# A change to a kernel

A Trainium2 kernel in raw Bass. Each change is traced through the code before it is run; then its result is given, and at the end why.

## The inputs

From the reference program:

~~~python
kernel_name = 'mk_gnn_ffn_d2_gnn_r8_08fe4e'
~~~

The reference program's inputs, by name, type and shape:

~~~text
x: float32 [6250, 256]
src: int32 [106250]
dst: int32 [106250]
edge_attr_64: float32 [106250, 64]
edge_weight: float32 [106250]
L0_gnn_W_edge: float32 [64, 256]
L0_gnn_W_rel: float32 [256, 256]
L0_gnn_b_rel: float32 [256]
L0_gnn_W_root: float32 [256, 256]
L0_gnn_gamma: float32 [256]
L0_gnn_beta: float32 [256]
L0_gnn_W_res: float32 [256, 256]
L0_ffn_Wg: float32 [256, 8]
L0_ffn_bg: float32 [8]
L0_ffn_W1: float32 [8, 256, 512]
L0_ffn_b1: float32 [8, 512]
L0_ffn_W2: float32 [8, 512, 256]
L0_ffn_b2: float32 [8, 256]
L1_gnn_W: float32 [256, 256]
L1_gnn_b: float32 [256]
L1_gnn_W1: float32 [256, 256]
L1_gnn_b1: float32 [256]
L1_gnn_W2: float32 [256, 256]
L1_gnn_b2: float32 [256]
L1_ffn_W1: float32 [256, 1024]
L1_ffn_b1: float32 [1024]
L1_ffn_Wg: float32 [1024, 8]
L1_ffn_bg: float32 [8]
L1_ffn_Wd: float32 [8, 1024, 256]
L1_ffn_bd: float32 [8, 256]
~~~

## The kernel

This version passes the check below. Parts that the changes do not touch are left out, as marked.

~~~python
from contextlib import ExitStack
import numpy as np
import concourse.bass as bass
from concourse import mybir
FP32 = mybir.dt.float32
BF16 = mybir.dt.bfloat16
FP16 = mybir.dt.float16
I32 = mybir.dt.int32
I16 = mybir.dt.int16
ALU = mybir.AluOpType
ACT = mybir.ActivationFunctionType
AX = mybir.AxisListType
EngineType = mybir.EngineType
P = 128
D = 256
KD = D // P
NODES = 6250
TILES = -(-NODES // P)
NODES_PAD = TILES * P
SLOTS = TILES + 1
EDGES = 106250
COLS = 832
# ... lines 23 to 26 left out
PAIR = 2
WIDTH = PAIR * P
AHEAD = 8
# ... lines 30 to 33 left out
TAB_NEED, TAB_TILE, TAB_SLOT, TAB_FREE = range(4)
EPS = 1e-5
HALVES = 2
HALF = EDGES_PAD // HALVES
RANK_BLOCKS = 16
# ... lines 39 to 41 left out
SORTS = HALVES * RANK_BLOCKS
UNITS = -(-(RANK_LEN + TILES * (RUN - 1)) // (RUN * P))
# ... lines 44 to 59 left out
GROUP = 7
GROUPS = TILES // GROUP
WIDE = 512
WIDES = -(-NODES_PAD // WIDE)
EXPERTS = 8
TOP0, TOP1 = 2, 1
HID0, HID1 = 512, 1024
CHUNKS0 = -(-((NODES_PAD * TOP0 + EXPERTS * (P - 1)) // P) // 2) * 2
# ... lines 68 to 73 stand in the diff
    return static(i) and i == 0
def pairs(eng, n, body):
    body(0, 0)
    body(1, 1)
    if n >= 4:
        with eng.Fori(1, n // 2) as i:
            body(i * 2, 0)
            body(i * 2 + 1, 1)
    if n % 2:
        body(n - 1, 0)
def unrolled(eng, n, body):
    whole = n // AHEAD
# ... lines 86 to 90 left out
class Core:
    def __init__(self, nc, ctx):
        self.nc, self.ctx, self.live = nc, ctx, []
    def sb(self, ctx, name, shape, dt):
        return ctx.enter_context(self.nc.sbuf_tensor(name, shape, dt))
    def ps(self, ctx, name, shape, dt=FP32):
        return ctx.enter_context(self.nc.psum_tensor(name, shape, dt))
    def sem(self, name):
        s = self.nc.alloc_semaphore(name=name)
        self.live.append(s)
        return s
# ... lines 102 to 105 left out
    def dram(self, name, shape, dt):
        return self.nc.dram_tensor(name, shape, dt, kind="Internal").ap()
# ... lines 108 to 113 left out
def tiles_view(a):
    return a.rearrange("(g a p) d -> g p a d", a=GROUP, p=P)
# ... lines 116 to 123 left out
def old(t, k):
    return not static(t) or t >= k
# ... lines 126 to 133 left out
def straight(eng, n, depth, body):
    for s in range(n + depth - 1):
        body(At(s, s % SLOT, None, n))
# ... lines 137 to 143 stand in the diff
        passed = c.sem(name + "_passed")
        loaded = [c.sem(f"{name}_loaded{u}") for u in range(2)]
        if ys is not None:
            r = c.sb(ctx, name + "_r", [P, 2, top, GROUP, D], FP32)
            z = c.sb(ctx, name + "_z", [P, 2, GROUP, D], FP32)
            at = c.sb(ctx, name + "_at", [P, 2, GROUP, top], I32)
            got = [c.sem(f"{name}_got{u}") for u in range(2)]
            stored = [c.sem(f"{name}_stored{u}") for u in range(2)]
# ... lines 152 to 158 stand in the diff
                y = c.sb(ctx, name + "_y", [P, 2, GROUP, D], FP32)
                turns = [range(a, min(a + 2, GROUP)) for a in range(0, GROUP, 2)]
                pt = [c.ps(ctx, f"{name}_pt{b}", [P, 2, KD, P]) for b in range(len(turns))]
# ... lines 162 to 176 left out
        block = ctx.enter_context(nc.Block())
        if beside is not None:
            beside(block)
        @block.sync
        def _(sp):
            def body(g, u):
# ... lines 183 to 190 stand in the diff
                    if old(g, 2):
                        pool.wait_ge(added, g - 1)
                    pool.tensor_copy(at[:, u], place[:, bass.ds(g * GROUP, GROUP)]).then_inc(staged, 1)
                    pool.wait_ge(staged, g + 1)
                    pool.sem_inc(passed, 1)
                    for t in range(GROUP):
                        for k in range(top):
                            pool.indirect_dma_start(
                                out=r[:, u, k, t], out_offset=None, in_=ys,
                                in_offset=bass.IndirectOffsetOnAxis(ap=at[:, u, t, k:k + 1], axis=0)).then_inc(got[u], 16)
                pairs(pool, GROUPS, body)
        @block.vector
        def _(dve):
            def body(g, u):
                if ys is not None:
                    dve.wait_ge(got[u], (g // 2) * per + per)
                    r0 = r[:, u, 0]
                    if prob is None:
                        nc.vector.tensor_tensor(r0, r0, r[:, u, 1], ALU.add).then_inc(partly, 1)
                    else:
                        nc.vector.tensor_tensor(r0, r0, prob[:, bass.ds(g * GROUP, GROUP)].unsqueeze(2).broadcast_to([P, GROUP, D]),
                                                ALU.mult).then_inc(partly, 1)
                    dve.wait_ge(partly, g + 1)
                    dve.wait_ge(loaded[u], (g // 2) * 16 + 16)
                    if old(g, 2):
                        dve.wait_ge(stored[u], (g // 2) * 16)
                        if norm is not None:
                            dve.wait_ge(normed, g - 1)
                    nc.vector.tensor_tensor(z[:, u], r0, x[:, u], ALU.add).then_inc(added, 1)
                    dve.wait_ge(added, g + 1)
                    rows = z
                else:
                    dve.wait_ge(loaded[u], (g // 2) * 16 + 16)
# ... lines 224 to 232 left out
                dve.sem_inc(passed, 1)
# ... lines 234 to 239 left out
                if row_scale is not None:
                    nc.vector.tensor_tensor(rs[:, u], rs[:, u], row_scale[:, bass.ds(g * GROUP, GROUP)],
                                            ALU.mult).then_inc(inverse, 1)
# ... lines 243 to 254 left out
        def _(act):
            def put(dst, g, tile, u, sem):
                act.dma_start(tiles_view(dst)[bass.ds(g, 1)].rearrange("o p a d -> p (o a) d"), tile[:, u]).then_inc(sem[u], 16)
            def body(g, u):
# ... lines 259 to 266 left out
                nc.scalar.activation(sd[:, u], mv[:, u, :, 1], ACT.Sqrt, bias=eps[:, 0:1]).then_inc(root, 1)
# ... lines 268 to 275 left out
                if old(g, 2):
                    act.wait_ge(turned_out[u], (g // 2) * 16)
                    act.sem_inc(passed, 1)
                for b, tiles in enumerate(turns):
                    act.wait_ge(turned, g * len(turns) + (b + 1))
                    act.sem_inc(passed, 1)
                    nc.scalar.activation(tt[:, u, :, tiles[0] * P:(tiles[-1] + 1) * P].rearrange("p k (a n) -> p a k n", n=P),
                                         pt[b][:, 0:len(tiles)], ACT.Copy).then_inc(copied, 1)
                act.wait_ge(copied, g * len(turns) + len(turns))
                act.sem_inc(passed, 1)
# ... lines 286 to 297 left out
            def _(pe):
                def body(g, u):
                    pe.wait_ge(normed, g + 1)
                    for b, tiles in enumerate(turns):
                        if old(g, 1):
                            pe.wait_ge(copied, g * len(turns) + (b + 1 - len(turns)))
                        for a in tiles:
                            for k in range(KD):
                                last = nc.tensor.transpose(pt[b][:, a % 2, k], y[:, u, a, k * P:(k + 1) * P], ident[:])
                        last.then_inc(turned, 1)
                pairs(pe, GROUPS, body)
@phase
def finish_graph(c, name, x_in, h_t, scale, shift, xn_t, w_res, ident, mv, x_out, beside=None):
    nc = c.nc
    with ExitStack() as ctx:
        x = c.sb(ctx, name + "_x", [P, SLOT, D], FP32)
# ... lines 314 to 318 left out
        po = [c.ps(ctx, f"{name}_po{u}", [P, KD, P]) for u in range(2)]
        loaded = [c.sem(f"{name}_loaded{u}") for u in range(SLOT)]
        stored = [c.sem(f"{name}_stored{u}") for u in range(SLOT)]
# ... lines 322 to 327 left out
        passed = c.sem(name + "_passed")
        block = ctx.enter_context(nc.Block())
# ... lines 330 to 332 left out
        def _(sp):
            def body(at):
                if now := at(0):
                    t, v, i = now
                    if old(t, SLOT):
                        sp.wait_ge(added, t - (SLOT - 1))
                    sp.dma_start(x[:, v], tile_rows(x_in, t)).then_inc(loaded[v], 16)
            pipeline(sp, TILES, 1, body)
# ... lines 341 to 412 left out
        x = c.sb(ctx, name + "_x", [P, SLOT, D], FP32)
# ... lines 414 to 423 left out
        po = [c.ps(ctx, f"{name}_po{u}", [P, 512]) for u in range(2)]
        pz = [c.ps(ctx, f"{name}_pz{u}", [P, KD, P]) for u in range(2)]
        loaded = [c.sem(f"{name}_loaded{u}") for u in range(SLOT)]
        stored = [c.sem(f"{name}_stored{u}") for u in range(SLOT)]
# ... lines 428 to 436 left out
        biased = c.sem(name + "_biased")
        added = c.sem(name + "_added")
        stats = c.sem(name + "_stats")
        passed = c.sem(name + "_passed")
        block = ctx.enter_context(nc.Block())
        @block.sync
        def _(sp):
            def body(at):
                if now := at(0):
                    t, v, i = now
                    if old(t, SLOT):
                        sp.wait_ge(biased, t - (SLOT - 1))
                    sp.dma_start(x[:, v], tile_rows(x_in, t)).then_inc(loaded[v], 16)
                if now := at(4):
                    t, v, i = now
                    sp.wait_ge(added, t + 1)
                    sp.dma_start(tile_rows(x_out, t), y[:, v]).then_inc(stored[v], 16)
            straight(sp, TILES, 5, body)
            for v in range(SLOT):
                sp.wait_ge(stored[v], 16 * ((TILES + SLOT - 1 - v) // SLOT))
# ... lines 457 to 500 left out
        def _(act):
            act.wait_ge(w_merged, 1)
            act.sem_inc(passed, 1)
            def body(at):
                if now := at(1):
                    t, v, i = now
                    act.wait_ge(second, t + 1)
                    if old(t, SLOT):
                        act.wait_ge(third, t - (SLOT - 1))
                    for m in range(KD):
                        last = nc.scalar.activation(h[:, v, m], pb[v % 2][:, m], ACT.Relu, bias=b_both[:, m:m + 1])
                    last.then_inc(relued, 1)
            straight(act, TILES, 2, body)
# ... lines 514 to 557 left out
def gate_pass(c, name, x_in, mv, eps, xn, scores, ident, wg, bg_row, w1=None, b1=None, beside=None):
# ... lines 559 to 562 left out
        x = c.sb(ctx, name + "_x", [P, SLOT, D], FP32)
# ... lines 564 to 574 left out
        loaded = [c.sem(f"{name}_loaded{u}") for u in range(SLOT)]
        stored = [c.sem(f"{name}_stored{u}") for u in range(SLOT)]
# ... lines 577 to 582 left out
        kept = c.sem(name + "_kept")
        passed = c.sem(name + "_passed")
        block = ctx.enter_context(nc.Block())
# ... lines 586 to 589 left out
            def body(at):
                if now := at(0):
                    t, v, i = now
                    if old(t, SLOT):
                        sp.wait_ge(normed, t - (SLOT - 1))
                    sp.dma_start(x[:, v], tile_rows(x_in, t)).then_inc(loaded[v], 16)
                if now := at(2):
                    t, v, i = now
                    sp.wait_ge(normed, t + 1)
                    sp.dma_start(tile_rows(xn, t), y[:, v]).then_inc(stored[v], 16)
# ... lines 600 to 681 left out
    def __init__(self, c, name, items, after=None):
        self.items, self.sem, self.after = items, c.nc.alloc_semaphore(name=name + "_fetched"), after
    def start(self, block):
        @block.sync
        def _(sp):
            if self.after is not None:
                sp.wait_ge(*self.after)
            for tile, src in self.items:
                sp.dma_start(tile, src).then_inc(self.sem, 16)
    def finish(self, block):
        @block.scalar
        def _(act):
            act.wait_ge(self.sem, 16 * len(self.items))
# ... lines 695 to 707 left out
        parts = c.sb(ctx, "ids_parts", [P, 4, COLS], I32)
        ew = c.sb(ctx, "ids_ew", [P, 3, COLS], FP32)
        loaded = c.sem("ids_loaded")
# ... lines 711 to 716 left out
        stored = c.sem("ids_stored")
        block = ctx.enter_context(nc.Block())
        @block.sync
        def _(sp):
            sp.dma_start(cols[:, 0], src_cols).then_inc(loaded_cols, 16)
            sp.dma_start(s_i[:], src_flat.rearrange("(p j) -> p j", p=P)).then_inc(loaded, 16)
            sp.dma_start(ew[:, 0], ew_cols).then_inc(loaded_ew, 16)
            sp.wait_ge(made, 1)
            sp.dma_start(ids_src.rearrange("(p j) -> p j", p=P), t_b[:]).then_inc(stored, 16)
            sp.wait_ge(shifted, 2)
            sp.dma_start(rec0.rearrange("(p j) w -> p (j w)", p=P), r0[:].rearrange("p j w -> p (j w)")).then_inc(stored, 16)
            sp.wait_ge(stored, 32)
        @block.scalar
        def _(act):
            act.dma_start(cols[:, 1], dst_cols).then_inc(loaded_cols, 16)
            act.dma_start(d_i[:], dst_flat.rearrange("(p j) -> p j", p=P)).then_inc(loaded, 16)
# ... lines 733 to 763 left out
    def __init__(self, c, ctx, name, consts, tab, lent=None):
        self.bucket, self.steps, self.ones, self.tab = consts["bucket"], consts["steps"], consts["ones"], tab
# ... lines 766 to 802 left out
        self.flat, self.at = flat, 0
# ... lines 804 to 808 left out
class Counts:
    BLOCK = RANK_COLS
    def __init__(self, c, ctx, carve, dst_flat, dst_tiles, src_tiles, pieces, deg_in, consts, tab, unsorted, src_part):
        self.c, self.dst_flat, self.consts, self.unsorted, self.src_part = c, dst_flat, consts, unsorted, src_part
        self.tiles, self.pieces, self.deg_in = (dst_tiles, src_tiles), pieces, deg_in
# ... lines 814 to 827 left out
    def beside(self, block):
        c, nc, consts = self.c, self.c.nc, self.consts
        K, B = RANK_BLOCKS, self.BLOCK
        ids, tile_ids, falls, hit, pc = self.ids, self.tile_ids, self.falls, self.hit, self.pc
        loaded = c.sem("ct_loaded")
        set_up = c.sem("ct_set_up")
        hits = c.sem("ct_hits")
        counted = c.sem("ct_counted")
# ... lines 836 to 857 left out
            nc.vector.tensor_copy(self.tile_of[:], consts["iota"][:, 0:BUCKETS].unsqueeze(2).broadcast_to([P, BUCKETS, B]))
# ... lines 859 to 904 left out
            nc.tensor.matmul(self.pt[0][0:1, 1:2], self.most[:], consts["ones"][:, 0:1], start=True, stop=True)
            pe.wait_ge(small_done, 1)
            nc.tensor.matmul(self.pt[0][:, 0:1], consts["before"][:], self.cnt[:], start=True, stop=True).then_inc(product, 1)
# ... lines 908 to 914 left out
        at = c.sb(ctx, name + "_attr", [PAIR * ATTR, P], FP32)
        rows = c.sb(ctx, name + "_rows", [P, PAIR, D], FP32)
# ... lines 917 to 928 left out
        passed = c.sem(name + "_passed")
        block = ctx.enter_context(nc.Block())
# ... lines 931 to 941 left out
        def _(sp):
            def body(n):
                sp.wait_ge(added, n * GROUPS + 1)
                sp.dma_start(rb[:].rearrange("p k w -> p (k w)"),
                             rec.rearrange("(q k) w -> q (k w)", k=PAIR)[bass.ds(n * P, P), :]).then_inc(got_rec, 16)
                sp.dma_start(at[:], attr_pairs[:, bass.ds(n * P, P)]).then_inc(got_at, 16)
            general(EngineType.SP, sp, body)
        @block.gpsimd
        def _(pool):
            def body(n):
                pool.wait_ge(got_rec, n * 16 + 16)
                pool.sem_inc(passed, 1)
                for k in range(PAIR):
                    pool.indirect_dma_start(out=rows[:, k], out_offset=None, in_=table,
                                            in_offset=bass.IndirectOffsetOnAxis(ap=rb[:, k, 0:1], axis=0)).then_inc(got_rows, 16)
            general(EngineType.Pool, pool, body)
# ... lines 958 to 996 left out
class EdgeSort:
    SLOTS = PERIOD * (RANK_BLOCKS + 1) + 1
    def __init__(self, c, ctx, name, ids, consts, pieces, part, sorted_, dest, tab, zero_fill):
        K = RANK_BLOCKS
        self.c, self.consts, self.pieces, self.part, self.sorted_, self.dest, self.zero_fill = c, consts, pieces, part, sorted_, dest, zero_fill
# ... lines 1002 to 1004 left out
        self.run = c.sb(ctx, name + "_run", [P, HALF_LEN], FP16)
        self.reached_run = c.sb(ctx, name + "_reached_run", [P, 1], FP32)
        self.place = c.sb(ctx, name + "_place", [P, 2, HALF_LEN], FP16)
        self.halves = c.sb(ctx, name + "_halves", [P, HALVES], FP16)
        self.runs_i = c.sb(ctx, name + "_runs_i", [P, 2, K], I32)
        self.runs = c.sb(ctx, name + "_runs", [P, K], FP32)
# ... lines 1011 to 1030 left out
        self.py = c.ps(ctx, name + "_py", [P, 512])
# ... lines 1032 to 1036 left out
        self.loaded = [c.sem(f"{name}_loaded{u}") for u in range(2)]
# ... lines 1038 to 1052 left out
        self.kept = c.sem(name + "_kept")
# ... lines 1054 to 1062 left out
        nc, K, consts = self.c.nc, RANK_BLOCKS, self.consts
        runs, first, end, tot, px, py = self.runs, self.first, self.end, self.tot, self.px, self.py
# ... lines 1065 to 1069 left out
        nc.vector.tensor_copy(self.high_of[:], consts["iota"][:, 0:HIGH].unsqueeze(2).broadcast_to([P, HIGH, TWICE]))
        nc.vector.tensor_copy(self.halves[:], consts["halves"][:]).then_inc(self.set_up, 1)
# ... lines 1072 to 1084 left out
        then(nc.vector.tensor_tensor_scan(end[:, 3], consts["ones"][:, 0:K], end[:, 2], tot[:, 1:2], ALU.mult, ALU.add))
# ... lines 1086 to 1089 left out
            nc.vector.tensor_scalar(self.leap[:, :, h], px[:, 0:K], consts["halves"][:, h:h + 1], None, ALU.mult)
# ... lines 1091 to 1094 left out
        nc, K, consts = self.c.nc, RANK_BLOCKS, self.consts
# ... lines 1096 to 1098 left out
        nc.tensor.matmul(self.py[:, 0:1], consts["before"][:], self.tot[:, 0:1], start=True, stop=True).then_inc(self.product, 1)
# ... lines 1100 to 1112 left out
        nc.vector.tensor_scalar(self.hit[:], self.ids_b[:, v], self.consts["bucket"][:, 0:1], None, ALU.is_equal).then_inc(self.hits, 1)
# ... lines 1114 to 1117 left out
        nc.vector.tensor_tensor_scan(self.run[:], self.consts["ones"][:, 0:1].broadcast_to([P, HALF_LEN]), self.hit[:], start[:, 0:1], ALU.mult, ALU.add).then_inc(self.scanned, 1)
# ... lines 1119 to 1181 left out
        whole = self.pick_lo[:, v].rearrange("p c n -> p (c n)")
# ... lines 1183 to 1200 left out
        self.c.nc.vector.tensor_scalar(self.reach[:], self.consts["iota"][:, 0:UNITS * P], self.first[:, k:k + 1], None,
                                       ALU.is_ge).then_inc(self.reached, 1)
# ... lines 1203 to 1212 left out
        at = self.px[:, 64:64 + UNITS * 2 * HALVES].rearrange("p (j h) -> p h j", h=2 * HALVES)
# ... lines 1214 to 1229 left out
    def tensor_slot(self, pe, n):
        k, r = divmod(n, PERIOD)
        K = RANK_BLOCKS
# ... lines 1233 to 1240 left out
    def scalar_slot(self, act, n):
        k, r = divmod(n, PERIOD)
        K = RANK_BLOCKS
# ... lines 1244 to 1277 left out
def aggregate_edges(c, name, table, rec, rec_words, blocks, steps, tab, node_ids, agg, attr_pairs=None, w_edge=None, beside=None, sort=None):
    nc = c.nc
    U = AHEAD
# ... lines 1281 to 1283 left out
        rows = c.sb(ctx, name + "_rows", [P, U, PAIR, D], FP32)
# ... lines 1285 to 1301 left out
        passed = c.sem(name + "_passed")
# ... lines 1303 to 1329 left out
            def body(g0, i, us):
                for u in us:
                    if not opening(i):
                        if u % 4 == 0:
                            free = numbers(EngineType.SP, TAB_FREE, g0 + u, min(4, us[-1] + 1 - u), 1, steps)
                        sp.wait_ge(summed, free[u % 4] & (1024 - 1))
                    sp.dma_start(rb[:, u].rearrange("p k w -> p (k w)"), rec_pairs[bass.ds((g0 + u) * P, P), :]).then_inc(got_rec[u], 16)
                    if u >= LANDING:
                        landing(u - LANDING, i)
                    elif not opening(i):
                        landing(u - LANDING + U, i - 1)
# ... lines 1341 to 1346 left out
                def body(s0, i, us):
                    for u in us:
                        if u % 4 == 0:
                            need = numbers(EngineType.Activation, TAB_NEED, s0 + u, min(4, us[-1] + 1 - u), 1, blocks)
                        after(act, summed, s0 + u, U)
                        act.dma_start(at[:, u], attr_pairs[:, bass.ds(need[u % 4] * P - P, P)]).then_inc(got_at[u], 16)
                        if (n := slot_after(u, i)) is not None:
                            sort.scalar_slot(act, n)
# ... lines 1355 to 1361 left out
        def _(pool):
            row_word = 0 if with_attr else 1
            def body(g0, i, us):
                for u in us:
                    pool.wait_ge(got_rec[u], i * 16 + 16)
                    pool.sem_inc(passed, 1)
                    for k in range(PAIR):
                        pool.indirect_dma_start(
                            out=rows[:, u, k], out_offset=None, in_=table,
                            in_offset=bass.IndirectOffsetOnAxis(ap=rb[:, u, k, row_word:row_word + 1], axis=0),
                        ).then_inc(got_rows[u], 16)
            repeated(pool, blocks, body)
# ... lines 1374 to 1496 left out
        def _(sp):
            for g in range(WIDES):
                n = slice(g * WIDE, g * WIDE + width(g))
                sp.dma_start(xn_t[:, :, n], xnt_in[:, :, n]).then_inc(got_xn[g], 16)
# ... lines 1501 to 1525 left out
        def _(act):
            for g in range(WIDES):
                act.wait_ge(multiplied, g + 1)
                for m in range(KD):
                    nc.scalar.activation(agg_t[:, m, g * WIDE:g * WIDE + width(g)], ph[g % 2][m][:, 0:width(g)], ACT.Relu,
                                         bias=b_rel[:, m:m + 1]).then_inc(relued, 1)
            act.wait_ge(small, 1)
            nc.scalar.activation(sd[:], mv[:, :, 1], ACT.Sqrt, bias=eps[:, 0:1]).then_inc(root, 1)
# ... lines 1534 to 1588 left out
class Degrees:
# ... lines 1590 to 1603 left out
    def beside(self, block):
# ... lines 1605 to 1652 left out
        def _(act):
            act.wait_ge(small, 4)
            nc.scalar.activation(self.sd[:], self.deg[:, 3], ACT.Sqrt).then_inc(root, 1)
            act.wait_ge(small, 7)
            act.dma_start(self.dinv_row.rearrange("(t p) -> t p", p=P), self.by_tile[:]).then_inc(stored, 16)
            act.wait_ge(stored, 16)
        @block.tensor
        def _(pe):
            def body(g, u):
                pe.wait_ge(weighted, g + 1)
                for j in range(UNROLL):
                    last = nc.tensor.matmul(self.pd[:, 0:3 * BUCKETS], self.node[:, u, :, j],
                                            self.weighted[:, u, j].rearrange("p f t -> p (f t)"),
                                            start=static(g) and g == 0 and j == 0, stop=False, skip_group_check=True)
                last.then_inc(multiplied, 1)
            pairs(pe, N, body)
            pe.wait_ge(small, 6)
            nc.tensor.transpose(self.pt[0:TILES, 0:P], self.dinv[:], self.ident[:]).then_inc(multiplied, 1)
@phase
def choose(c, name, scores, top, chunks, consts, place, expert, prob=None, beside=None):
    nc = c.nc
    E = EXPERTS
    with ExitStack() as ctx:
# ... lines 1676 to 1698 left out
        def _(act):
            if prob is not None:
                act.wait_ge(done, 2)
                nc.scalar.activation(probs[:, 1], probs[:, 0], ACT.Exp).then_inc(raised, 1)
# ... lines 1703 to 1761 left out
        def _(pe):
            pe.wait_ge(done, (6 if prob is not None else 1) + 3)
            m = mask[:].rearrange("p t e -> p (t e)")
# ... lines 1765 to 1790 stand in the diff
                if old(g, 2):
# ... lines 1792 to 1819 stand in the diff
        po = [c.ps(ctx, f"{name}_po{u}", [P, 512]) for u in range(2)]
        loaded = [c.sem(f"{name}_loaded{u}") for u in range(2)]
        stored = [c.sem(f"{name}_stored{u}") for u in range(2)]
        x_turned = c.sem(name + "_x_turned")
# ... lines 1824 to 1827 left out
        out_done = c.sem(name + "_out_done")
        passed = c.sem(name + "_passed")
# ... lines 1830 to 1843 left out
        def runs(n):
            return not static(n) or 0 <= n < chunks
        def number(eng, n):
            return eng.value_load(expert[0:1, bass.ds(n, 1)], min_val=0, max_val=EXPERTS - 1)
        @block.sync
# ... lines 1849 to 1855 stand in the diff
        def _(pe):
            def body(s, u):
                if runs(s):
                    pe.wait_ge(loaded[u], (s // 2) * 16 + 16)
# ... lines 1860 to 1863 left out
                    last.then_inc(x_turned, 1)
# ... lines 1865 to 1878 left out
                if runs(n):
                    e = number(pe, n)
                    if old(n, 2):
                        pe.wait_ge(out_done, n - 1)
# ... lines 1883 to 1891 left out
        def _(act):
            def body(s, u):
                n, v = s - 1, 1 - u
                if runs(n):
                    for b in range(nh):
                        act.wait_ge(up, n * nh + (b + 1))
                        if old(n, 2) and b == 0:
                            act.wait_ge(down, n - 1)
                        for m in range(b * 4, b * 4 + 4):
                            bias = w_own[:, v, KD * hid + m:KD * hid + m + 1] if own else b1[:, m:m + 1]
# ... lines 1902 to 1914 stand in the diff
                if runs(s):
                    if own:
                        e = number(dve, s)
                        if old(s, 2):
                            dve.wait_ge(active, s * nh + (nh - 2 * nh))
                            dve.sem_inc(passed, 1)
                        nc.vector.tensor_copy(w_own[:, u], w1[:, bass.ds(e, 1)].rearrange("p o n -> p (o n)")).then_inc(fetched, 1)
                    dve.wait_ge(x_turned, s + 1)
# ... lines 1923 to 1925 left out
                n, v = s - 2, u
                if runs(n):
                    e = number(dve, n)
# ... lines 1929 to 1936 stand in the diff
    nc = c.nc
    loaded = c.sem(name + "_loaded")
    with ExitStack() as ctx:
        block = ctx.enter_context(nc.Block())
        @block.sync
        def _(sp):
            for tile, src in items:
                sp.dma_start(tile, src).then_inc(loaded, 16)
            sp.wait_ge(loaded, 16 * len(items))
def const_arrays():
# ... lines 1947 to 1949 left out
    return {
# ... lines 1951 to 1955 left out
        "last_bucket": (tile == TILES)[:, None].astype(f),
        "tile_mask": ((half[:, None] == np.arange(HALVES)[None, :]) & (tile >= 1)[:, None] & (tile <= TILES)[:, None]).astype(f),
        "unit_of": (np.arange(UNITS)[None, :] * P + q[:, None]).astype(f),
# ... lines 1959 to 1964 stand in the diff
    }
def weights_view(w):
    return w.rearrange("(k p) n -> p k n", p=P)
# ... lines 1968 to 1972 left out
def program(nc, a, out):
    with ExitStack() as ctx:
        c = Core(nc, ctx)
        rows = {k: c.dram(k, [NODES_PAD, D], FP32) for k in ("xn0", "x1", "xn1", "x2", "y2", "x3", "xn3")}
        ids_src = c.dram("ids_src", [EDGES_PAD], BF16)
        rec0 = c.dram("rec0", [EDGES_PAD, REC0], I32)
        rec1 = c.dram("rec1", [REC1_ROWS, REC1], I32)
# ... lines 1980 to 1989 stand in the diff
        earlier = c.sb(ctx, "earlier", [P, P], FP32)
        node_ids = c.sb(ctx, "node_ids", [P, NODES_PAD], I16)
        iota = c.sb(ctx, "iota", [P, UNITS * P], FP32)
        dinv = c.sb(ctx, "dinv", [P, TILES], FP32)
        tab = [c.sb(ctx, f"tab{i}", [1, 4, n], I32) for i, n in enumerate((STEPS0, STEPS1))]
        unsorted = c.sb(ctx, "unsorted", [1, 1], I32)
        mv = c.sb(ctx, "mv", [P, TILES, 2], FP32)
# ... lines 1997 to 2004 stand in the diff
        sizes = (("before", P), ("within", P), ("leap", P), ("last_bucket", 1), ("tile_mask", HALVES), ("unit_of", UNITS), ("steps", STEPS1))
        with ExitStack() as ctx_g:
            agg_t = c.sb(ctx_g, "agg_t", [P, KD, NODES_PAD], FP32)
# ... lines 2008 to 2011 left out
            with ExitStack() as ctx_c:
                pieces = c.sb(ctx_c, "pieces", [P, COLS, PIECES], BF16)
                src_part = c.sb(ctx_c, "src_part", [P, RANK_BLOCKS], FP32)
# ... lines 2015 to 2030 stand in the diff
                    src_tiles = c.sb(ctx_o, "src_tiles", [P, COLS], BF16)
                    tile_ids(c, a["src"], a["dst"], ids_src, rec0, pieces, dst_tiles, src_tiles, a["src_cols"], a["dst_cols"], a["ew_cols"])
                    counts = Counts(c, ctx_o, Carve(agg_t[:].rearrange("p k n -> p (k n)")), a["dst"], dst_tiles[:], src_tiles[:], pieces, deg_in, consts, tab[0], unsorted, src_part)
                    def while_norming(block):
                        @block.gpsimd
                        def _(pool):
                            pool.memset(zeros[:], 0.0).then_inc(zeroed, 1)
                        counts.beside(block)
                    rows_pass(c, "ln0", a["x"], norm=(eps, None, rows["xn0"], xnt, ident, None), beside=while_norming)
# ... lines 2040 to 2048 stand in the diff
                                beside=fetch.both, sort=sort)
                c.clear(first)
            scatter = UnitScatter(c, sorted_, dest, rec1)
            xn_t = c.sb(ctx_g, "xn_t", [P, KD, NODES_PAD], FP32)
            aggregate_any_order(c, "eu", rows["xn0"], rec0, unsorted, node_ids, agg_t, a["attr_pairs"], w_edge)
            first_dense(c, agg_t, xn_t, xnt, w["w_rel"], w["w_root"], v["b_rel"], v["gamma"], v["beta"], eps, scale, shift, ident,
                        beside=lambda b: scatter.part(b, "fd", 8))
            finish_graph(c, "o0", a["x"], agg_t, scale, shift, xn_t, w["w_res"], ident, mv, rows["x1"],
                         beside=lambda b: scatter.part(b, "o0", 6))
        with ExitStack() as ctx_f:
            expert = c.sb(ctx_f, "expert0", [1, CHUNKS0], I32)
            scores = c.sb(ctx_f, "scores0", [P, TILES, EXPERTS], FP32)
            gate_pass(c, "g0", rows["x1"], mv, eps, rows["xn1"], scores, ident, wg0, bg0,
                      beside=lambda b: scatter.part(b, "g0", 10))
            w1 = c.sb(ctx_f, "w1_0", [P, EXPERTS, KD * HID0 + HID0 // P], FP32)
            w2 = c.sb(ctx_f, "w2_0", [P, EXPERTS, HID0 // P, D], FP32)
            b2 = c.sb(ctx_f, "b2_0", [P, EXPERTS, D], FP32)
# ... lines 2066 to 2074 left out
                scatter.part(block, "c0", 2)
            choose(c, "c0", scores, TOP0, CHUNKS0, consts, place0, expert, beside=while_choosing)
            with ExitStack() as ctx_d:
                degrees = Degrees(c, ctx_d, deg, dinv, dinv_row, ident, iota)
# ... lines 2079 to 2094 stand in the diff
            dinv_b = c.sb(ctx_g, "dinv_b", [P, NODES_PAD], FP32)
            fetch = Prefetch(c, "l1d", [(w[k][:], weights_view(a["L1_gnn_" + k])) for k in w] + [(v[k][:], a["L1_gnn_" + k]) for k in v]
                             + [(b2[:], row_view(a["L1_gnn_b2"], D)), (dinv_b[:], row_view(dinv_row, NODES_PAD)),
# ... lines 2098 to 2101 left out
        with ExitStack() as ctx_f:
            place = c.sb(ctx_f, "place1", [P, TILES, TOP1], I32)
            prob = c.sb(ctx_f, "prob", [P, TILES], FP32)
            expert = c.sb(ctx_f, "expert1", [1, CHUNKS1], I32)
            scores = c.sb(ctx_f, "scores1", [P, TILES, EXPERTS], FP32)
            w2 = c.sb(ctx_f, "w2_1", [P, EXPERTS, HID1 // P, D], FP32)
            b2 = c.sb(ctx_f, "b2_1", [P, EXPERTS, D], FP32)
# ... lines 2109 to 2141 left out
~~~

## The check

Each version is built for the chip and then run in the instruction-level simulator with its race detector on. The run must end, and the outputs must be finite and agree with the reference within bounds. A version can fail by a data race, a semaphore race, a deadlock, NaN or inf, wrong values, a read of memory that it has not written, or a refusal by the build. The simulator fills memory that was never written with NaN and refuses most reads of bytes that still belong to an earlier tile.

## Change 1, to the kernel above

~~~diff
--- before.py
+++ after.py
@@ -68,6 +68,8 @@
 CHUNKS1 = -(-((NODES_PAD * TOP1 + EXPERTS * (P - 1)) // P) // 2) * 2
 REC0 = 2
 REC1 = 3
+ADDRESSED = D + 4
+WHOLE = 2 * D + 4
 def static(t):
     return isinstance(t, int)
 def opening(i):
@@ -137,7 +139,7 @@
 def tile_rows(a, t):
     return a[bass.ds(t * P, P), :]
 @phase
-def rows_pass(c, name, x_in, ys=None, place=None, top=0, prob=None, x_out=None, norm=None, beside=None):
+def rows_pass(c, name, x_in, ys=None, place=None, top=0, prob=None, x_out=None, norm=None, beside=None, in_order=False):
     nc = c.nc
     with ExitStack() as ctx:
         x = c.sb(ctx, name + "_x", [P, 2, GROUP, D], FP32)
@@ -152,7 +154,7 @@
             staged = c.sem(name + "_staged")
             partly = c.sem(name + "_partly")
             added = c.sem(name + "_added")
-            per = 16 * GROUP * top
+            per = 16 * top if in_order else 16 * GROUP * top
         if norm is not None:
             eps, row_scale, out, turned_t, ident, keep = norm
             if keep is None:
@@ -183,8 +185,11 @@
                 if old(g, 2):
                     sp.wait_ge(normed if ys is None else added, g - 1)
                 sp.dma_start(x[:, u], tiles_view(x_in)[bass.ds(g, 1)].rearrange("o p a d -> p (o a) d")).then_inc(loaded[u], 16)
+                if in_order:
+                    for k in range(top):
+                        sp.dma_start(r[:, u, k], tiles_view(ys[k])[bass.ds(g, 1)].rearrange("o p a d -> p (o a) d")).then_inc(got[u], 16)
             pairs(sp, GROUPS, body)
-        if ys is not None:
+        if ys is not None and not in_order:
             @block.gpsimd
             def _(pool):
                 def body(g, u):
@@ -1765,26 +1770,48 @@
             nc.tensor.matmul(pk[:, 0:TILES * E], consts["earlier"][:], m, start=True, stop=True)
             nc.tensor.matmul(pn[:, 0:TILES * E], consts["ones"][:], m, start=True, stop=True).then_inc(counted, 1)
 @phase
-def dispatch(c, name, xn, place, top, xs, beside=None):
+def dispatch(c, name, xn, place, top, xs, beside=None, rows_id=None, x_rows=None, prob=None):
     nc = c.nc
     with ExitStack() as ctx:
-        x = c.sb(ctx, name + "_x", [P, 2, GROUP, D], FP32)
+        width = xs.shape[1]
+        sources = top if rows_id is not None else 1
+        x = c.sb(ctx, name + "_x", [P, 2, sources, GROUP, width], FP32)
         at = c.sb(ctx, name + "_at", [P, 2, GROUP, top], I32)
         loaded = [c.sem(f"{name}_loaded{u}") for u in range(2)]
         gone = [c.sem(f"{name}_gone{u}") for u in range(2)]
         staged = c.sem(name + "_staged")
+        addressed = c.sem(name + "_addressed")
         passed = c.sem(name + "_passed")
         block = ctx.enter_context(nc.Block())
         if beside is not None:
             beside(block)
         per = 16 * GROUP * top
+        parts = [(xn, k, 0) for k in range(sources)] + ([(x_rows, 0, D)] if x_rows is not None else [])
         @block.sync
         def _(sp):
             def body(g, u):
                 if not (static(g) and g < 2):
                     sp.wait_ge(gone[u], (g // 2) * per)
-                sp.dma_start(x[:, u], tiles_view(xn)[bass.ds(g, 1)].rearrange("o p a d -> p (o a) d")).then_inc(loaded[u], 16)
+                for rows, k, at_word in parts:
+                    sp.dma_start(x[:, u, k, :, at_word:at_word + D],
+                                 tiles_view(rows)[bass.ds(g, 1)].rearrange("o p a d -> p (o a) d")).then_inc(loaded[u], 16)
             pairs(sp, GROUPS, body)
+        if rows_id is not None:
+            @block.vector
+            def _(dve):
+                def body(g, u):
+                    if not (static(g) and g < 2):
+                        dve.wait_ge(gone[u], (g // 2) * per)
+                    tiles = bass.ds(g * GROUP, GROUP)
+                    word = width - 4
+                    if prob is not None:
+                        nc.vector.tensor_copy(x[:, u, 0, :, word + 1], prob[:, tiles])
+                    for k in range(sources):
+                        last = nc.vector.tensor_copy(x[:, u, k, :, word].bitcast(I32), rows_id[:, tiles, k])
+                    last.then_inc(addressed, 1)
+                nc.vector.memset(x[:, :, :, :, width - 4:], 0.0).then_inc(addressed, 1)
+                dve.wait_ge(addressed, 1)
+                pairs(dve, GROUPS, body)
         @block.gpsimd
         def _(pool):
             def body(g, u):
@@ -1792,28 +1819,41 @@
                     pool.wait_ge(gone[u], (g // 2) * per)
                     pool.sem_inc(passed, 1)
                 pool.tensor_copy(at[:, u], place[:, bass.ds(g * GROUP, GROUP)]).then_inc(staged, 1)
-                pool.wait_ge(loaded[u], (g // 2) * 16 + 16)
+                pool.wait_ge(loaded[u], ((g // 2) * 16 + 16) * len(parts))
                 pool.sem_inc(passed, 1)
+                if rows_id is not None:
+                    pool.wait_ge(addressed, g + 2)
+                    pool.sem_inc(passed, 1)
                 pool.wait_ge(staged, g + 1)
                 pool.sem_inc(passed, 1)
                 for t in range(GROUP):
                     for k in range(top):
                         pool.indirect_dma_start(
                             out=xs, out_offset=bass.IndirectOffsetOnAxis(ap=at[:, u, t, k:k + 1], axis=0),
-                            in_=x[:, u, t], in_offset=None).then_inc(gone[u], 16)
+                            in_=x[:, u, k if sources > 1 else 0, t], in_offset=None).then_inc(gone[u], 16)
             pairs(pool, GROUPS, body)
             pool.wait_ge(gone[0], per * ((GROUPS + 1) // 2))
             pool.wait_ge(gone[1], per * (GROUPS // 2))
 @phase
-def experts(c, name, xs, ys, chunks, expert, ident, hid, w1, b1, w2, b2, beside=None):
+def experts(c, name, xs, ys, chunks, expert, ident, hid, w1, b1, w2, b2, beside=None, slots=None):
     nc = c.nc
     nh = hid // 512
     kh = hid // P
     own = b1 is None
     with ExitStack() as ctx:
-        x = c.sb(ctx, name + "_x", [P, 2, D], FP32)
+        width = xs.shape[1]
+        addressed, whole = width >= ADDRESSED, width == WHOLE
+        x = c.sb(ctx, name + "_x", [P, 2, width], FP32)
         x_t = c.sb(ctx, name + "_xt", [P, 2, KD, P], FP32)
         h_t = c.sb(ctx, name + "_ht", [P, 2, kh, P], FP32)
+        if addressed:
+            rows_at = c.sb(ctx, name + "_rows_at", [P, chunks], I32)
+            at = c.sb(ctx, name + "_at", [P, 2, 1], I32)
+            noted = c.sem(name + "_noted")
+            staged = c.sem(name + "_staged")
+        if whole:
+            kept = c.sb(ctx, name + "_kept", [P, 2, D + 4], FP32)
+            biased = c.sem(name + "_biased")
         y = c.sb(ctx, name + "_y", [P, 2, D], FP32)
         px = [c.ps(ctx, f"{name}_px{u}", [P, KD, P]) for u in range(2)]
         ph = [[c.ps(ctx, f"{name}_ph{u}{b}", [P, 4, P]) for b in range(nh)] for u in range(2)]
@@ -1849,7 +1889,9 @@
         def _(sp):
             def body(n, u):
                 if old(n, 2):
-                    sp.wait_ge(x_turned, n - 1)
+                    sp.wait_ge(noted if addressed else x_turned, n - 1)
+                    if addressed:
+                        sp.wait_ge(x_turned, n - 1)
                 sp.dma_start(x[:, u], xs[bass.ds(n * P, P), :]).then_inc(loaded[u], 16)
             pairs(sp, chunks, body)
         @block.tensor
@@ -1902,13 +1944,31 @@
                             last = nc.scalar.activation(h_t[:, v, m], ph[v][b][:, m % 4], ACT.Gelu, bias=bias)
                         last.then_inc(active, 1)
                 n, v = s - 2, u
-                if runs(n):
+                if runs(n) and not addressed:
                     act.wait_ge(out_done, n + 1)
                     act.sem_inc(passed, 1)
                     act.dma_start(ys[bass.ds(n * P, P), :], y[:, v]).then_inc(stored[v], 16)
             stages(act, body)
-            for v in range(2):
-                act.wait_ge(stored[v], 16 * (chunks // 2))
+            if not addressed:
+                for v in range(2):
+                    act.wait_ge(stored[v], 16 * (chunks // 2))
+        if addressed:
+            @block.gpsimd
+            def _(pool):
+                def body(n, u):
+                    pool.wait_ge(out_done, n + 1)
+                    pool.sem_inc(passed, 1)
+                    if old(n, 2):
+                        pool.wait_ge(stored[u], (n // 2) * 16)
+                        pool.sem_inc(passed, 1)
+                    pool.tensor_copy(at[:, u], rows_at[:, bass.ds(n, 1)]).then_inc(staged, 1)
+                    pool.wait_ge(staged, n + 1)
+                    pool.sem_inc(passed, 1)
+                    pool.indirect_dma_start(out=ys, out_offset=bass.IndirectOffsetOnAxis(ap=at[:, u, 0:1], axis=0),
+                                            in_=y[:, u], in_offset=None).then_inc(stored[u], 16)
+                pairs(pool, chunks, body)
+                for v in range(2):
+                    pool.wait_ge(stored[v], 16 * (chunks // 2))
         @block.vector
         def _(dve):
             def body(s, u):
@@ -1929,8 +1989,23 @@
                     dve.wait_ge(down, n + 1)
                     if old(n, 2):
                         dve.wait_ge(stored[v], (n // 2) * 16)
-                    nc.vector.tensor_tensor(y[:, v], po[v][:, 0:D], b2[:, bass.ds(e, 1)].rearrange("p o n -> p (o n)"),
-                                            ALU.add).then_inc(out_done, 1)
+                    with_bias = nc.vector.tensor_tensor(y[:, v], po[v][:, 0:D], b2[:, bass.ds(e, 1)].rearrange("p o n -> p (o n)"), ALU.add)
+                    if whole:
+                        with_bias.then_inc(biased, 1)
+                        dve.wait_ge(biased, n + 1)
+                        dve.wait_ge(noted, n + 1)
+                        nc.vector.scalar_tensor_tensor(y[:, v], y[:, v], kept[:, v, D + 1:D + 2], kept[:, v, 0:D],
+                                                       ALU.mult, ALU.add).then_inc(out_done, 1)
+                    else:
+                        with_bias.then_inc(out_done, 1)
+                if runs(s) and addressed:
+                    dve.wait_ge(loaded[u], (s // 2) * 16 + 16)
+                    code = x[:, u, width - 4:width - 3].bitcast(I32)
+                    if whole:
+                        if old(s, 2):
+                            dve.wait_ge(out_done, s - 1)
+                        nc.vector.tensor_copy(kept[:, u], x[:, u, D:])
+                    nc.vector.tensor_scalar(rows_at[:, bass.ds(s, 1)], code, slots[:, bass.ds(s, 1)], None, ALU.max).then_inc(noted, 1)
             stages(dve, body)
 @phase
 def load_all(c, name, items):
@@ -1959,6 +2034,8 @@
         "steps": np.arange(STEPS1, dtype=f)[None, :],
         "node_ids": np.arange(NODES_PAD, dtype=np.int16)[None, :],
         "iota": np.arange(UNITS * P, dtype=f)[None, :],
+        "rows_id": (CHUNKS0 * P + np.arange(TOP0)[None, None, :] * NODES_PAD + np.arange(TILES)[None, :, None] * P + q[:, None, None]).astype(np.int32),
+        "slots": (np.arange(CHUNKS0)[None, :] * P + q[:, None]).astype(f),
         "earlier": (q[:, None] < q[None, :]).astype(f),
         "ident": np.eye(P, dtype=f),
         "halves": (half[:, None] == np.arange(HALVES)[None, :]).astype(f),
@@ -1980,10 +2057,11 @@
         xnt = c.dram("xnt", [P, KD, NODES_PAD], FP32)
         deg_in = c.dram("deg_in", [P, DEG_LEN], BF16)
         dinv_row = c.dram("dinv_row", [NODES_PAD], FP32)
-        xs = [c.dram(f"xs{i}", [n * P, D], FP32) for i, n in enumerate((CHUNKS0, CHUNKS1))]
-        ys = [c.dram(f"ys{i}", [n * P, D], FP32) for i, n in enumerate((CHUNKS0, CHUNKS1))]
+        xs = [c.dram("xs0", [CHUNKS0 * P, ADDRESSED], FP32), c.dram("xs1", [CHUNKS1 * P, D], FP32)]
+        ys = [c.dram("ys0", [CHUNKS0 * P + TOP0 * NODES_PAD, D], FP32), c.dram("ys1", [CHUNKS1 * P, D], FP32)]
         ident = c.sb(ctx, "ident", [P, P], FP32)
         eps = c.sb(ctx, "eps", [P, 1], FP32)
+        slots = c.sb(ctx, "slots", [P, CHUNKS0], FP32)
         ones = c.sb(ctx, "ones", [P, P], FP32)
         halves = c.sb(ctx, "halves", [P, HALVES], FP32)
         bucket = c.sb(ctx, "bucket", [P, 1], FP32)
@@ -1997,8 +2075,9 @@
         w_edge = c.sb(ctx, "w_edge", [PAIR * ATTR, D], FP32)
         wg0 = c.sb(ctx, "wg0", [P, KD, EXPERTS], FP32)
         bg0 = c.sb(ctx, "bg0", [P, EXPERTS], FP32)
+        rows_id = c.sb(ctx, "rows_id", [P, TILES, TOP0], I32)
         place0 = c.sb(ctx, "place0", [P, TILES, TOP0], I32)
-        consts = {"ident": ident, "ones": ones, "halves": halves, "bucket": bucket, "earlier": earlier, "node_ids": node_ids, "iota": iota}
+        consts = {"ident": ident, "ones": ones, "halves": halves, "bucket": bucket, "earlier": earlier, "slots": slots, "node_ids": node_ids, "iota": iota}
         set_const = c.sem("set_const")
         sorted_ = c.sb(ctx, "sorted", [P, SORTS, HIGH, REC1], I32)
         dest = c.sb(ctx, "dest", [P, HALVES, RANK_BLOCKS, UNITS], I32)
@@ -2015,16 +2094,17 @@
                 for k, n in sizes:
                     consts[k] = c.sb(ctx_c, k, [P, n], FP32)
                 widths = {"steps": STEPS1, "node_ids": NODES_PAD, "iota": UNITS * P}
-                names = ("ident", "halves", "bucket", "earlier", "node_ids", "iota") + tuple(k for k, n in sizes)
+                names = ("ident", "slots", "halves", "bucket", "earlier", "node_ids", "iota") + tuple(k for k, n in sizes)
                 load_all(c, "const", [(w_edge[k * ATTR:(k + 1) * ATTR], a["L0_gnn_W_edge"]) for k in range(PAIR)]
-                         + [(consts[k][:], a[k].broadcast_to([P, widths[k]]) if k in widths else a[k]) for k in names])
+                         + [(consts[k][:], a[k].broadcast_to([P, widths[k]]) if k in widths else a[k]) for k in names]
+                         + [(rows_id[:], a["rows_id"])])
                 with nc.Block() as block:
                     @block.vector
                     def _(dve):
                         nc.vector.memset(ones[:], 1.0).then_inc(set_const, 1)
                         nc.vector.memset(eps[:], EPS).then_inc(set_const, 1)
                         dve.wait_ge(set_const, 2)
-                zeros = c.sb(ctx_c, "zeros", [P, CHUNKS0 * D // 128], FP32)
+                zeros = c.sb(ctx_c, "zeros", [P, WHOLE // 2], FP32)
                 zeroed = c.sem("fill_zeroed")
                 with ExitStack() as ctx_o:
                     dst_tiles = c.sb(ctx_o, "dst_tiles", [P, COLS], BF16)
@@ -2040,9 +2120,9 @@
                 fetch = Prefetch(c, "l0d", [(w[k][:], weights_view(a["L0_gnn_W" + k[1:]])) for k in w]
                                  + [(v[k][:], a["L0_gnn_" + k]) for k in v]
                                  + [(wg0[:], weights_view(a["L0_ffn_Wg"])), (bg0[:], row_view(a["L0_ffn_bg"], EXPERTS))])
-                zero_fill = [(x.rearrange("(p r) d -> p (r d)", p=P)[:, j * n * D // 32:(j + 1) * n * D // 32].rearrange("p (i m) -> p i m", i=4),
-                              zeros[:, 0:n * D // 128].unsqueeze(1).broadcast_to([P, 4, n * D // 128]))
-                             for x, n in zip(xs, (CHUNKS0, CHUNKS1)) for j in range(32)]
+                zero_fill = [(x.rearrange("(p r) d -> p (r d)", p=P)[:, 2 * j * x.shape[1]:2 * (j + 1) * x.shape[1]].rearrange("p (i m) -> p i m", i=4),
+                              zeros[:, 0:x.shape[1] // 2].unsqueeze(1).broadcast_to([P, 4, x.shape[1] // 2]))
+                             for x, n in zip(xs, (CHUNKS0, CHUNKS1)) for j in range(n // 2)]
                 first = len(c.live)
                 sort = EdgeSort(c, ctx_c, "so", ids_src, consts, pieces, src_part, sorted_, dest, tab[1], zero_fill)
                 aggregate_edges(c, "e0", rows["xn0"], rec0, REC0, BLOCKS0, STEPS0, tab[0], node_ids, agg_t, a["attr_pairs"], w_edge,
@@ -2079,16 +2159,17 @@
                 def while_dispatching(block):
                     fetch.finish(block)
                     degrees.beside(block)
-                dispatch(c, "d0", rows["xn1"], place0, TOP0, xs[0], beside=while_dispatching)
-            experts(c, "x0", xs[0], ys[0], CHUNKS0, expert, ident, HID0, w1, None, w2, b2,
-                    beside=lambda b: scatter.part(b, "x0", SORTS))
+                dispatch(c, "d0", rows["xn1"], place0, TOP0, xs[0], beside=while_dispatching, rows_id=rows_id)
+            experts(c, "x0", xs[0], ys[0], CHUNKS0, expert, ident, HID0, w1, None, w2, b2, slots=slots)
         w1 = c.sb(ctx, "w1_1", [P, KD, HID1], FP32)
         b1 = c.sb(ctx, "b1_1", [P, HID1 // P], FP32)
         wg = c.sb(ctx, "wg1", [P, HID1 // P, EXPERTS], FP32)
         bg = c.sb(ctx, "bg1", [P, EXPERTS], FP32)
         with ExitStack() as ctx_g:
             agg = c.sb(ctx_g, "agg2", [P, KD, NODES_PAD], FP32)
-            rows_pass(c, "m0", rows["x1"], ys[0], place0, TOP0, x_out=rows["x2"], norm=(eps, dinv, rows["y2"], None, None, agg))
+            in_order = [ys[0][CHUNKS0 * P + k * NODES_PAD:CHUNKS0 * P + (k + 1) * NODES_PAD, :] for k in range(TOP0)]
+            rows_pass(c, "m0", rows["x1"], in_order, None, TOP0, x_out=rows["x2"], norm=(eps, dinv, rows["y2"], None, None, agg), in_order=True,
+                      beside=lambda b: scatter.part(b, "m0", SORTS))
             w = {k: c.sb(ctx_g, "s" + k, [P, KD, D], FP32) for k in ("W", "W1", "W2")}
             v = {k: c.sb(ctx_g, "s" + k, [P, KD], FP32) for k in ("b", "b1")}
             b2 = c.sb(ctx_g, "sb2", [P, D], FP32)
~~~

### Trace

1. Hunks in order.
- Constants `ADDRESSED` = 260, `WHOLE` = 516.
- `rows_pass`: flag `in_order`; `per` becomes 16*top; `sp` loads `r[:, u, k]` on `got[u]`; the pool block is dropped.
- `dispatch`: `x` becomes [P, 2, sources, 7, width]; `parts`; new semaphore `addressed`; a vector block; changed waits and scatter source.
- `experts`: `x` width, `rows_at`, `at`, `noted`, `staged`; the `sp` waits; the store moves from scalar to gpsimd; the vector engine adds a `max`.
- Constants `rows_id`, `slots`; shapes of `xs`, `ys`; `zeros`, `zero_fill`; the call sites, with `scatter.part` moved from "x0" to "m0".

2. Sizes. TILES = 49, NODES_PAD = 6272, GROUPS = 7. For CHUNKS0, (12544+1016)//128 = 105, rounded to 106. For CHUNKS1, 7288//128 = 56. So `xs0` is [13568, 260] and `ys0` is [13568+12544, 256] = [26112, 256].

3. `rows_pass` in order. Per group, `sp` raises `got[u]` by 16 for k=0 and for k=1, so 32. The vector engine waits `(g // 2) * per + per`, with per = 32: g=0 gives 32, g=5 on u=1 gives 96, g=6 on u=0 gives 128 after four groups. No partial sum is awaited: a load for g+2 is issued only after `added` reaches g+1, which the vector engine raises after its `got` wait for g. Is `r` overwritten too early? For g=2, `sp` waits `added` >= 1, and that add reads `r0` and follows `dve.wait_ge(partly, g + 1)`, whose instruction read `r[:, u, 1]`. Both reads are past, so the slot is free.

4. The removed pool block took away `staged` and the `at` copy. The printed uses of `staged` were all inside it, and `place=None` is used only there. The views `ys[0][13568 + k*6272 : ...]` have 6272 rows and divide as (7, 7, 128). `tiles_view` maps group g, tile a, partition p to row (g*7+a)*128+p, the row that `rows_id` names with `arange(TILES)*P + q`. The layouts agree.

5. `dispatch`, loading. `parts` is [(xn,0,0),(xn,1,0)], so `loaded[u]` rises 32 per group. Pool waits `((g // 2) * 16 + 16) * 2`: 32 for g=0, 64 for g=2, 128 for g=6. The next load waits for `gone[u]`, so only full counts are met. The Trainium skill's DMA page warns that DMAs in flight sharing one semaphore make intermediate counts meaningless; here only the total of both is awaited.

6. `dispatch`, vector block. The memset covers words 256..259 of all 28 rows and raises `addressed` to 1, which `dve.wait_ge(addressed, 1)` awaits before overwriting word 256. Group g raises it to g+2 and pool waits `g + 2`. The DMA writes words 0..255 only, so bytes are disjoint. Reuse: at g=2 the vector engine waits `gone[0]` >= 224, all 14 scatters of group 0. Does an increment only on `last` cover the k=0 copy? The Trainium skill's tensor page calls the VectorE queue strict FIFO, and the increment sits on the later instruction of that queue. The copies do not read each other.

7. Legality of the copies. `.bitcast(I32)` keeps the 4-byte size; the input is int32 too. The vector page says FP32 compute is exact below 2^24, and the greatest code is 26111. Nothing touches PSUM. The memset pattern has four free dimensions, 2, 2, 7, 4; the SBUF page describes a 4-D tensor layout, and the outer three also fold to 28 with step 260.

8. Scatter. Row width is 260 on both sides; `in_=x[:, u, k, t]` carries code 13568 + k*6272 + node. Words 257..259 come from the memset. Could k=0 and k=1 of a padding node share a place, losing one code? Two unordered scatters would then write one row of `xs` in the earlier version as well, which its race check would meet if it tracks rows. `choose` is mostly left out, so this remains a small residue.

9. `Degrees.beside` is attached before the new vector block, so the vector stream runs it first and `dispatch` copies later. Its printed parts wait on `small`, `weighted` and similar, none raised by `dispatch`. Pool only starts scattering later; no cycle is visible.

10. Zero fill. For `xs0`, a partition holds 106*260 = 27560 words; pieces of 520, j = 0..52, end at 27560. i=4 gives m=130, within `zeros` width 258. For `xs1`, 56*256 = 14336 words; pieces of 512, j = 0..27. Coverage is complete if every item is issued. The list grows from 64 to 53+28 = 81, and the lines of `EdgeSort` that issue and await it are left out. A fixed count there would leave rows unwritten, but nothing printed shows one.

11. `experts`, codes. Unused rows read code 0, so max(0, slot) is the slot number n*128+q, below 13568. Used rows have code >= 13568, above every slot. Destinations are therefore distinct and inside 26112 rows. The int32 input and fp32 `[P, 1]` scalar are legal, and `slots` is loaded by `load_all` through `names`.

12. `experts`, waits. `sp` for n=2 waits `noted` >= 1 and `x_turned` >= 1: both readers of slot 0 done. The vector engine waits `loaded[u]` at `(s // 2) * 16 + 16`: 16 for s=0, 848 for s=104. The next load on that slot cannot start before `noted`, so the count is exact.

13. Does pool read `rows_at` before it is written? Pool waits only `out_done` >= n+1. Column n is written in vector stage s=n; `out_done` for n is raised in stage n+2 by a later instruction of the same FIFO queue. That closes the read. For `at[:, u]`, chunk n=2 waits `stored[0]` >= 16 before the copy, and `staged` >= n+1 precedes the scatter. `y[:, v]` is protected by the vector wait `stored[v]` >= (n//2)*16, now raised by pool. The last waits are 16*53 on each slot; pool handles 53 even and 53 odd chunks.

14. Cycle test at stage s: the vector engine waits for `down` of s-2 before raising `noted` for s. PE stage s needs load s, which needs `noted` >= s-1, raised through stage s-2. The `stored` wait for n needs pool's store of n-2, which needs `out_done` from stage s-2. All point backwards.

15. Is the `ys0` tail read only where written? Each (node, k) pair is scattered once into `xs0`, and each of 106 chunks writes its 128 rows by code, giving 12544 tail rows. Pool waits all stores before the phase ends, then "m0" reads.

16. `scatter.part(b, "m0", SORTS)` follows 8+6+10+2 = 26 earlier groups. `sorted_` and `dest` live in the outer `ctx`, so they survive, and `ctx_g` for layer 1's edges comes after `m0`. The part's body is left out.

17. Space: `dispatch` x grows 14336 to 29120 bytes, `rows_id` adds 392, `slots` 424, `rows_at` 424. The total cannot be formed since `Degrees`, HIGH and others are left out. In that phase the printed large items are about 74 KB of expert weights and biases, while the two 50176-byte graph tensors are gone.

18. Weighing. No printed line yields a fault. The residues are the unseen consumer of the longer `zero_fill`, padding-node places, and space. The riskiest new access is pool's read of `rows_at` column n, closed by `pool.wait_ge(out_done, n + 1)`, since that increment follows the column's write in the vector queue. The forecast is a pass.

Verdict before the run: it passes the check (chance of passing: 80 in 100).

### Result

The version passed the check. It also gave the right result on a Trainium2 chip.

## Why change 1 passed

A near version failed with a data race:

~~~text
RaceCondition: Single-core race (core 0)
WRITE(ys0) without proper synchronization with prior op WRITE(ys0) that updates x0_stored1 to 816, but this WRITE only waited on x0_stored1 >= 800 since its last clear or decrement (447 increments before that are not counted). Both are SDMA packets (numbered per (queue, engine) ring, over the whole run, in the order their producers registered them): prior is packets on SWDGE queue 0 (qPoolDynamic) engines 8,9,10,11,12,13,14,15 (#1213 on engine 0); current is packets on SWDGE queue 0 (qPoolDynamic) engines 0,1,2,3,4,5,6,7,8,9,10,11,12,13,14,15 (#1214 on engine 0): the two DMAs spray these bytes [cut]
[cut]
~~~

From that version to this one (the hunks that bear on the fault; 3 others are left out):

~~~diff
--- before.py
+++ after.py
@@ -2006,7 +2006,5 @@
                             dve.wait_ge(out_done, s - 1)
                         nc.vector.tensor_copy(kept[:, u], x[:, u, D:])
-                        nc.vector.tensor_scalar(rows_at[:, bass.ds(s, 1)], code, -1, last_row, ALU.mult, ALU.add).then_inc(noted, 1)
-                    else:
-                        nc.vector.tensor_copy(rows_at[:, bass.ds(s, 1)], code).then_inc(noted, 1)
+                    nc.vector.tensor_scalar(rows_at[:, bass.ds(s, 1)], code, slots[:, bass.ds(s, 1)], None, ALU.max).then_inc(noted, 1)
             stages(dve, body)
 @phase
@@ -2037,5 +2035,6 @@
         "node_ids": np.arange(NODES_PAD, dtype=np.int16)[None, :],
         "iota": np.arange(UNITS * P, dtype=f)[None, :],
-        "rows_id": (1 + np.arange(TOP0)[None, None, :] * NODES_PAD + np.arange(TILES)[None, :, None] * P + q[:, None, None]).astype(np.int32),
+        "rows_id": (CHUNKS0 * P + np.arange(TOP0)[None, None, :] * NODES_PAD + np.arange(TILES)[None, :, None] * P + q[:, None, None]).astype(np.int32),
+        "slots": (np.arange(CHUNKS0)[None, :] * P + q[:, None]).astype(f),
         "earlier": (q[:, None] < q[None, :]).astype(f),
         "ident": np.eye(P, dtype=f),
@@ -2060,7 +2059,8 @@
         dinv_row = c.dram("dinv_row", [NODES_PAD], FP32)
         xs = [c.dram("xs0", [CHUNKS0 * P, ADDRESSED], FP32), c.dram("xs1", [CHUNKS1 * P, D], FP32)]
-        ys = [c.dram("ys0", [1 + TOP0 * NODES_PAD, D], FP32), c.dram("ys1", [CHUNKS1 * P, D], FP32)]
+        ys = [c.dram("ys0", [CHUNKS0 * P + TOP0 * NODES_PAD, D], FP32), c.dram("ys1", [CHUNKS1 * P, D], FP32)]
         ident = c.sb(ctx, "ident", [P, P], FP32)
         eps = c.sb(ctx, "eps", [P, 1], FP32)
+        slots = c.sb(ctx, "slots", [P, CHUNKS0], FP32)
         ones = c.sb(ctx, "ones", [P, P], FP32)
         halves = c.sb(ctx, "halves", [P, HALVES], FP32)
@@ -2161,5 +2161,5 @@
                     degrees.beside(block)
                 dispatch(c, "d0", rows["xn1"], place0, TOP0, xs[0], beside=while_dispatching, rows_id=rows_id)
-            experts(c, "x0", xs[0], ys[0], CHUNKS0, expert, ident, HID0, w1, None, w2, b2)
+            experts(c, "x0", xs[0], ys[0], CHUNKS0, expert, ident, HID0, w1, None, w2, b2, slots=slots)
         w1 = c.sb(ctx, "w1_1", [P, KD, HID1], FP32)
         b1 = c.sb(ctx, "b1_1", [P, HID1 // P], FP32)
@@ -2168,5 +2168,5 @@
         with ExitStack() as ctx_g:
             agg = c.sb(ctx_g, "agg2", [P, KD, NODES_PAD], FP32)
-            in_order = [ys[0][1 + k * NODES_PAD:1 + (k + 1) * NODES_PAD, :] for k in range(TOP0)]
+            in_order = [ys[0][CHUNKS0 * P + k * NODES_PAD:CHUNKS0 * P + (k + 1) * NODES_PAD, :] for k in range(TOP0)]
             rows_pass(c, "m0", rows["x1"], in_order, None, TOP0, x_out=rows["x2"], norm=(eps, dinv, rows["y2"], None, None, agg), in_order=True,
                       beside=lambda b: scatter.part(b, "m0", SORTS))
~~~

The easiest place to break is the destination of the gpsimd scatter into `ys`. Of the earlier stores, chunk n waits only for those counted by `stored[u]`, its own slot, so chunks n-1 and n may be in flight together. No wait orders them, so their rows must differ.

The line that ensures it is `nc.vector.tensor_scalar(rows_at[:, bass.ds(s, 1)], code, slots[:, bass.ds(s, 1)], None, ALU.max)`. An unused row of `xs0` carries code 0 and goes to its own slot number n*128+q, below 13568. A used row has a code from 13568 to 26111, once per node and k.

The near version copied `code` as it stood. Its `rows_id` began at 1, so every unused row went to row 0 of `ys0`. The message fits. `x0_stored1` reaches 816 with the store of chunk 101 (51*16), and pool had waited for 800 before it. The next write, packet #1214 after #1213, is likely chunk 102, which waits only on `stored[0]`. Both write row 0.

The rule comes from the message and the DMA page: two DMAs on one queue that write the same bytes are not ordered by the queue; the page asks for a wait on the completion semaphore. That page also wants unique indices within one scatter, which the slot numbers give. Row 0 was not in the rows that "m0" reads.

The trace in hindsight. The forecast was right. Step 11 decided it: unused rows get max(0, slot), used rows lie at 13568 or above, so "Destinations are therefore distinct". Step 13 gives the waits per slot but does not say that neighbouring chunks overlap, and step 18 names the `rows_at` read as the riskiest access instead of the scatter's destination.

One remark in step 16 is false: it says that `ctx_g` comes after `m0`, but the printed code opens `with ExitStack() as ctx_g:` and allocates `agg` before it calls `rows_pass` for "m0" inside that block. The verdict does not rest on it, since `sorted_` and `dest` live in the outer `ctx`. The recounted 106 and 56 chunks, 224, 848, 27560, 14336, 26111 and 29120 hold.

Steps 8, 9, 10, 16 and 17 rested partly on left-out lines. The pass settles the longer `zero_fill` list, the places of padding nodes as far as the race check sees them, the unit scatter beside "m0", and the space.

To carry over. When a change sends rows out by an indirect DMA with waits kept per slot, check where the unused rows go: the DMA page asks for unique indices within a DMA, and every destination must be distinct across the DMAs that may be in flight together, even if the shared row is never read.
